# A change to a kernel

A Trainium2 kernel in raw Bass. Each change is traced through the code before it is run; then its result is given, and at the end why.

## The inputs

From the reference program:

~~~python
kernel_name = 'mk_decoder_preln_d2_seqx_r8_7674d2'
~~~

The reference program's inputs, by name, type and shape:

~~~text
x: float32 [16, 64, 256]
ctx_2048: float32 [16, 64, 256]
pos_BxS2: int32 [16, 64]
itok_BxS_4096_4607: int32 [16, 64]
mask_BxS2_ik0: int32 [16, 64]
L0_attn_Wqkv_w: float32 [768, 256]
L0_attn_Wqkv_b: float32 [768]
L0_attn_out_w: float32 [256, 256]
L0_attn_out_b: float32 [256]
L0_xattn_Wq: float32 [256, 256]
L0_xattn_bq: float32 [256]
L0_xattn_Wk: float32 [256, 256]
L0_xattn_bk: float32 [256]
L0_xattn_Wv: float32 [256, 256]
L0_xattn_bv: float32 [256]
L0_xattn_Wo: float32 [256, 256]
L0_xattn_bo: float32 [256]
L0_xattn_ln_gamma: float32 [256]
L0_xattn_ln_beta: float32 [256]
L0_xattn_residual_scale: float32 []
L0_ffn_norm_w: float32 [256]
L0_ffn_gate_w: float32 [32, 256]
L0_ffn_w13: float32 [32, 256, 256]
L0_ffn_w2: float32 [32, 128, 256]
L0_ffn_shared_gate_w: float32 [256, 128]
L0_ffn_shared_up_w: float32 [256, 128]
L0_ffn_shared_down_w: float32 [128, 256]
L1_attn_w_qkv: float32 [768, 256]
L1_attn_w_o: float32 [256, 256]
L1_xattn_Wq: float32 [2048, 256]
L1_xattn_Wk: float32 [512, 256]
L1_xattn_Wv: float32 [512, 256]
L1_xattn_Wo: float32 [256, 2048]
L1_xattn_q_norm_w: float32 [128]
L1_xattn_k_norm_w: float32 [128]
L1_ffn_gate_w: float32 [64, 256]
L1_ffn_gu_w: float32 [64, 128, 256]
L1_ffn_dp_w: float32 [64, 256, 64]
L1_ffn_sh_gate_w: float32 [64, 256]
L1_ffn_sh_up_w: float32 [64, 256]
L1_ffn_sh_down_w: float32 [256, 64]
L1_ffn_sh_gate1_w: float32 [1, 256]
~~~

## The kernel

This version passes the check below. Parts that the changes do not touch are left out, as marked.

~~~python
import numpy as np
import concourse.bass as bass
from concourse import mybir
from contextlib import ExitStack
F32 = mybir.dt.float32
F16 = mybir.dt.float16
BF16 = mybir.dt.bfloat16
I32 = mybir.dt.int32
U32 = mybir.dt.uint32
ALU = mybir.AluOpType
ACT = mybir.ActivationFunctionType
AX = mybir.AxisListType
P = 128
B, S, D = 16, 64, 256
NT = B * S // P
DC = D // P
H = 16
HD = D // H
HG = P // HD
QH = 64 // HD
NP = H // 2
OW = 2 * (HD + 1)
QSCALE = float(HD) ** -0.5
H_UP, W_UP = 32.0, 64.0
PASSES = ((0, 0), (1, 0), (0, 1))
class Store:
# ... lines 27 to 30 left out
    def sb(self, name, shape, dt=F32):
        return self.stack.enter_context(self.nc.sbuf_tensor(name, shape, dt))
# ... lines 33 to 41 left out
    def sems(self, prefix, names):
        return [self.sem(f"{prefix}_{n}") for n in names.split()]
# ... lines 44 to 47 left out
def looped(eng, body, tiles=NT):
    with eng.Fori(0, tiles // 2) as i:
        body(i * 2, 0)
        body(i * 2 + 1, 1)
def skewed(eng, early, mixed, late):
    early(0, 0)
    mixed(0, 0, 1, 1)
    with eng.Fori(0, (NT - 4) // 2) as i:
        mixed(i * 2 + 1, 1, i * 2 + 2, 0)
        mixed(i * 2 + 2, 0, i * 2 + 3, 1)
    mixed(NT - 3, 1, NT - 2, 0)
    mixed(NT - 2, 0, NT - 1, 1)
# ... lines 60 to 74 stand in the diff
        hT = sb(f"{tag}hT", [P, 2, DC, P])
        qT = sb(f"{tag}qT", [P, 2, DC, P])
        KB = sb(f"{tag}KB", [P, DC, QH, P])
        V2 = sb(f"{tag}V2", [P, 2, NP, 2, OW])
        sc = sb(f"{tag}sc", [P, 2, H, S])
        rs = sb(f"{tag}rs", [P, 3, H])
        cn = sb(f"{tag}cn", [P, 2, D])
        cT = sb(f"{tag}cT", [P, 2, DC, P])
# ... lines 83 to 97 stand in the diff
        p_t = ps(f"{tag}pt", [P, 2, 512])
        p_v = ps(f"{tag}pv", [P, 512])
        p_o = ps(f"{tag}po", [P, 512])
        p_qg = p_q[:, 0:D].rearrange("p (g t) -> p g t", g=DC)
        p_kg = p_k[:, 0:D].rearrange("p (g t) -> p g t", g=DC)
        p_h = p_v[:, D:2 * D].rearrange("p (c t) -> p c t", c=DC)
        p_tp = p_t[:, :, :].rearrange("p a (n t) -> p (a n) t", t=P)
        p_sc = p_s[:, :, :].rearrange("p a (h k) -> p (a h) k", k=S)
        p_st = p_s[:, :, :].rearrange("p a (n t) -> p a n t", t=P)
        O = p_o[:, 0:NP * OW].rearrange("p (h d) -> p h d", d=HD + 1)
        (var_ok, rstd_ok, hn_ok, turned, hT_ok, qk_ok, q_out, k_out, v_ok, v_out, s_ok, s_out,
         exp_ok, pt_ok, pt_out, o_ok, o_out, ct_ok, ct_out, proj_ok, zeroed, dve_step, max_ok,
         dvar_ok, drstd_ok, r_step, l_step, res_ok, pool_step, ready, xb_ok) = m.sems(
            tag, "var_ok rstd_ok hn_ok turned hT_ok qk_ok q_out k_out v_ok v_out s_ok s_out"
                 " exp_ok pt_ok pt_out o_ok o_out ct_ok ct_out proj_ok zeroed dve_step max_ok"
                 " dvar_ok drstd_ok r_step l_step res_ok pool_step ready xb_ok")
        block = m.stack.enter_context(nc.Block())
        if ahead:
            block.sync(ahead)
# ... lines 117 to 124 stand in the diff
                col = par * (HD + 1) + HD
                pool.memset(V2[64 * par:64 * par + 64, :, :, :, col:col + 1], 1.0).then_inc(zeroed, 1)
            def root(n):
                u = n % 2
                pool.wait_ge(var_ok, n + 1)
# ... lines 130 to 177 stand in the diff
                act.wait_ge(turned, n + 1)
                act.activation(hT[:, n % 2, :, :], p_h, ACT.Copy).then_inc(hT_ok, 1)
            def q_copy(n):
                u = n % 2
                act.wait_ge(qk_ok, n + 1)
                if causal:
# ... lines 184 to 195 stand in the diff
                    ins = act.activation(sc[:, u, h, :], p_sc[:, h, :], ACT.Exp, bias=nb[:, h:h + 1], scale=QSCALE)
                ins.then_inc(exp_ok, 1)
            def pt_copy(n):
                act.wait_ge(pt_ok, n + 1)
                act.activation(PT[:, n % 2, :, :], p_tp, ACT.Copy).then_inc(pt_out, 1)
# ... lines 201 to 254 stand in the diff
                                  start=True, stop=False, skip_group_check=True)
# ... lines 256 to 262 stand in the diff
                                                KB[rows, g, :, ts], start=not causal, stop=True, skip_group_check=causal)
                        else:
                            for par in range(2):
                                for r in range(2):
                                    rows = slice(64 * r, 64 * r + 64)
                                    ins = pe.matmul(p_st[S * par:S * par + S, r, 2 * g:2 * g + 2, ts],
                                                    qT[rows, u, g, ts], KB[rows, g, par:QH:2, ts], start=True, stop=True)
                ins.then_inc(s_ok, 1)
            def turn_probs(n):
                pe.wait_ge(exp_ok, n + 1)
                for j in range(NP):
# ... lines 274 to 280 stand in the diff
                    pe.wait_ge(res_ok, n)
                E = sc[:, u, :, :].rearrange("p (a c) k -> p a (c k)", c=2)
                for j in range(NP):
                    pr = pair_of(j)
                    for b in range(2):
                        lhs = (E if cross else PT[:, u, :, :])[:, j, S * b:S * b + S]
                        ins = pe.matmul(p_o[S * b:S * b + S, OW * pr:OW * pr + OW], lhs, V2[:, u, pr, b, :], start=True, stop=True)
                ins.then_inc(o_ok, 1)
            def turn_ctx(n):
                pe.wait_ge(o_out, n + 1)
                for c in range(DC):
                    ins = pe.transpose(p_o[:, P * c:P * c + P], cn[:, n % 2, P * c:P * c + P], ident[:, :])
                ins.then_inc(ct_ok, 1)
# ... lines 294 to 335 stand in the diff
                dve.tensor_scalar(mv[:, u, 2:3], mv[:, u, 1:2], 1e-5, None, ALU.add).then_inc(var_ok, 1)
# ... lines 337 to 343 stand in the diff
                    src, mask = bcast(p_kg[:, g, :], 1, QH), bcast(hmask[:, :], 2, P)
# ... lines 345 to 351 stand in the diff
                dve.wait_ge(v_ok, n + 1)
                for b in range(2):
                    for par in range(2):
                        src = p_v[S * b:S * b + S, 0:D].rearrange("p (n a d) -> p n a d", a=2, d=HD)[:, :, par, :]
                        dst_ = V2[64 * par:64 * par + 64, u, :, b, par * (HD + 1):par * (HD + 1) + HD]
# ... lines 357 to 373 stand in the diff
                dve.tensor_reduce(mx[:, :], p_sc, AX.X, ALU.max).then_inc(max_ok, 1)
                dve.wait_ge(max_ok, n + 1)
# ... lines 376 to 444 stand in the diff
    return 16 * len(pairs)
XH, KVH, XD = 16, 4, 128
XSCALE = float(1.0 / np.sqrt(np.float32(XD)))
RH = XD // 2
KEYS = 2 * S
NTAB = B + NT
TWO_PI = 6.283185307179586
PI_A = float(np.frombuffer(np.array([np.float32(TWO_PI).view(np.uint32) & 0xFFFF8000], np.uint32).tobytes(), np.float32)[0])
PI_B = float(np.frombuffer(np.array([np.float32(TWO_PI - PI_A).view(np.uint32) & 0xFFFF8000], np.uint32).tobytes(), np.float32)[0])
PI_C = float(np.float32(TWO_PI - PI_A - PI_B))
ROUND = 12582912.0
PI_MAX = 3.1415925
class Split:
    COLS = DC * (XH + 2 * KVH) * XD
    def __init__(self, g, loaded):
        self.raw = g.sb("xraw", [P, self.COLS])
        self.parts = g.sb("xparts", [P, 2, self.COLS], F16)
        self.loaded, self.high_ok, self.low_ok = loaded, g.sem("xw_high_ok"), g.sem("xw_low_ok")
    def share(self, n):
        return bass.ds(n * (self.COLS // NT), self.COLS // NT)
    def high(self, act, n):
        if type(n) is int and n == 0:
            act.wait_ge(self.loaded, 64)
        act.activation(self.parts[:, 0, self.share(n)], self.raw[:, self.share(n)], ACT.Copy, scale=W_UP)
        act.activation(self.raw[:, self.share(n)], self.raw[:, self.share(n)], ACT.Copy, scale=W_UP).then_inc(self.high_ok, 1)
    def low(self, pool, n):
        pool.wait_ge(self.high_ok, n + 1)
        pool.tensor_tensor(self.parts[:, 1, self.share(n)], self.raw[:, self.share(n)], self.parts[:, 0, self.share(n)],
                           ALU.subtract).then_inc(self.low_ok, 1)
# ... lines 474 to 477 left out
class RopeTables:
    def __init__(self, g, a, room):
# ... lines 480 to 489 left out
        self.loaded, self.step, self.trig, self.made = (g.sem(f"tab_{n}") for n in ("loaded", "step", "trig", "made"))
        self.steps = 0
# ... lines 492 to 496 left out
    def then(self, dve, ins):
        self.steps += 1
        ins.then_inc(self.step, 1)
        dve.wait_ge(self.step, self.steps)
    def angles(self, dve):
        ang, turns = self.ang[:, :, :], self.turns[:, :, :]
        dve.wait_ge(self.loaded, 64)
# ... lines 504 to 537 left out
def attention128(nc, C, w):
    x, ident, neghalf, ctxT = C["x"], C["ident"], C["neghalf"], C["ctxT"]
    tc, ts = C["rope"].tab_c, C["rope"].tab_s
    m = Store(nc)
    NSQ = XH + 2 * KVH
    with m.stack:
        sb, ps = m.sb, m.ps
        wq, wk, wv, wo, loaded = (w[k] for k in ("wq", "wk", "wv", "wo", "loaded"))
        st = sb("xst", [P, 2, 6])
        mv = sb("xmv", [P, 2, 4])
        hn = sb("xhn", [P, 2, D])
# ... lines 549 to 559 left out
        E = sb("xE", [P, XH, KEYS])
        mx = sb("xmx", [P, XH])
        nb = sb("xnb", [P, XH])
        sm = sb("xsm", [P, XH])
        rc = sb("xrc", [P, XH])
        PT = sb("xPT", [P, 2, 4, P])
# ... lines 566 to 569 left out
        p_o = [ps(f"xpo{i}", [P, 512]) for i in range(2)]
        (stat_ok, var_ok, rstd_ok, hn_ok, ctx_ok, r_ok, sq_ok, rope_ok, v_out, add_ok, ms_ok, sr_ok, ss_ok,
         scaled, t_ok, t_out, s_ok, max_ok, nb_ok, exp_ok, rc_ok, e_ok, o_ok, o_out, proj_ok, x_ok, high_ok, chigh_ok) = m.sems(
# ... lines 573 to 586 left out
        def _(pool):
            def root(n, u):
                pool.wait_ge(var_ok, n + 1)
                pool.tensor_tensor(mv[:, u, 3:4], mv[:, u, 2:3], neghalf[:, 0:1], ALU.pow).then_inc(rstd_ok, 1)
            def add(n, k):
                pool.wait_ge(rope_ok, n * 6 + k + 1)
                blk = qr[:, 4 * k:4 * k + 4, :]
                pool.tensor_tensor(blk, blk, t2[:, k % 2, :, :], ALU.add).then_inc(add_ok, 1)
# ... lines 595 to 617 left out
        def _(act):
            def turned(j, dst, src):
                act.wait_ge(t_ok, j + 1)
                act.activation(dst, src, ACT.Copy).then_inc(t_out, 1)
            def own(t):
                return t.rearrange("p c (b k) -> p c b k", b=2)
            def h_out(n, u, j, bank):
                act.wait_ge(t_ok, j + 1)
                act.activation(hs[:, u, 0, :, :], p_t[bank][:, 0:DC, :], ACT.Copy, scale=H_UP)
                act.activation(kv[:, u, 0, :, :, S:KEYS], own(p_t[bank][:, 0:DC, :]), ACT.Copy, scale=H_UP).then_inc(high_ok, 1)
                act.activation(kv[:, u, 0, :, :, 0:S], own(ctxT[:, :, bass.ds(n * P, P)]), ACT.Copy, scale=H_UP).then_inc(chigh_ok, 1)
# ... lines 629 to 637 left out
            def v_copy(n, u, k):
                act.wait_ge(r_ok, n * 8 + k + 1)
                act.activation(V[:, u, (k - 5) // 2, :, :], p_r[k % 2][:, :, :], ACT.Copy, scale=1.0 / (H_UP * W_UP)).then_inc(v_out, 1)
            def exps(n, k):
# ... lines 642 to 646 left out
                ins.then_inc(exp_ok, 1)
            def pt_copy(n, k, j, bank):
                turned(j, PT[:, k % 2, :, :], p_t[bank][:, :, :])
            def o_copy(n, u, k):
                act.wait_ge(o_ok, n * 4 + k + 1)
                act.activation(OT[:, 8 * (k % 2):8 * (k % 2) + 8, k // 2, :],
                               p_o[(u + k) % 2][:, :].rearrange("p (h q) -> p h q", q=S), ACT.Copy).then_inc(o_out, 1)
# ... lines 654 to 715 left out
        def _(pe):
            def turn_h(n, u, j, bank):
                pe.wait_ge(hn_ok, n + 1)
# ... lines 719 to 735 left out
            def scores(n, k):
                b, half = k // 2, k % 2
                pe.wait_ge(exp_ok, n * 4 + max(k - 1, 0))
# ... lines 739 to 749 left out
            def pv(n, u, k, j):
# ... lines 751 to 755 left out
                if k == 0:
                    pe.wait_ge(v_out, n * 2 + 2)
# ... lines 758 to 761 left out
            def project(n, u, quarter):
                if quarter == 0:
                    pe.wait_ge(o_out, n * 4 + 4)
                for h in range(4 * quarter, 4 * quarter + 4):
                    ins = pe.matmul(p_o[u][:, 0:D], OT[:, h, :, :].rearrange("p b q -> p (b q)"), wo[:, h, :],
                                    start=(h == 0), stop=(h == XH - 1))
                if quarter == 3:
                    ins.then_inc(proj_ok, 1)
# ... lines 770 to 775 left out
            pe.wait_ge(loaded, 64)
# ... lines 777 to 851 left out
        def _(dve):
            def tile_of(n):
                return x[:, bass.ds(n, 1), :].rearrange("p a d -> p (a d)")
            def norm_a(n, u):
                dve.bn_stats(st[:, u, :], tile_of(n))
                dve.drain()
                dve.bn_aggr(mv[:, u, 0:2], st[:, u, :]).then_inc(stat_ok, 1)
                dve.wait_ge(stat_ok, n + 1)
                dve.tensor_scalar(mv[:, u, 2:3], mv[:, u, 1:2], 1e-5, None, ALU.add).then_inc(var_ok, 1)
            def norm_b(n, u):
                dve.wait_ge(rstd_ok, n + 1)
                dve.tensor_scalar(hn[:, u, :], tile_of(n), mv[:, u, 0:1], mv[:, u, 3:4], ALU.subtract, ALU.mult).then_inc(hn_ok, 1)
            def low(n, u, bank):
                own = lambda t: t.rearrange("p c (b k) -> p c b k", b=2)
                dve.wait_ge(high_ok, n + 1)
                dve.scalar_tensor_tensor(hs[:, u, 1, :, :], p_t[bank][:, 0:DC, :], H_UP, hs[:, u, 0, :, :], ALU.mult, ALU.subtract)
                dve.scalar_tensor_tensor(kv[:, u, 1, :, :, S:KEYS], own(p_t[bank][:, 0:DC, :]), H_UP, kv[:, u, 0, :, :, S:KEYS],
                                         ALU.mult, ALU.subtract).then_inc(t_out, 1)
                dve.wait_ge(chigh_ok, n + 1)
                dve.scalar_tensor_tensor(kv[:, u, 1, :, :, 0:S], own(ctxT[:, :, bass.ds(n * P, P)]), H_UP, kv[:, u, 0, :, :, 0:S],
                                         ALU.mult, ALU.subtract).then_inc(ctx_ok, 1)
            def rope(n, i):
                k = RING[i]
                src, blk = p_r[k % 2], qr[:, 4 * i:4 * i + 4, :]
# ... lines 876 to 881 left out
                dve.tensor_reduce(ss[:, 4 * i:4 * i + 4], sq[:, i % 2, :, :], AX.X, ALU.add).then_inc(ss_ok, 1)
# ... lines 883 to 887 left out
            def mean_square(n, part):
                dve.wait_ge(ss_ok, n * 6 + (4, 6)[part])
                dve.tensor_scalar(sv[:, RMS[part]], ss[:, RMS[part]], 1.0 / XD, 1e-6 * (H_UP * W_UP) ** 2, ALU.mult, ALU.add).then_inc(ms_ok, 1)
# ... lines 891 to 895 left out
            def maxes(n, k):
                c = slice(4 * k, 4 * k + 4)
                dve.wait_ge(s_ok, n * 4 + k + 1)
                dve.tensor_reduce(mx[:, c], p_s[k % 2][:, :, :], AX.X, ALU.max).then_inc(max_ok, 1)
                dve.wait_ge(max_ok, n * 4 + k + 1)
                dve.tensor_scalar(nb[:, c], mx[:, c], -XSCALE, None, ALU.mult).then_inc(nb_ok, 1)
            def normalise(n, k):
                c = slice(4 * k, 4 * k + 4)
                dve.wait_ge(exp_ok, n * 4 + k + 1)
                dve.reciprocal(rc[:, c], sm[:, c]).then_inc(rc_ok, 1)
                dve.wait_ge(rc_ok, n * 4 + k + 1)
                dve.tensor_tensor(E[:, c, :], E[:, c, :], bcast(rc[:, c], 2, KEYS), ALU.mult).then_inc(e_ok, 1)
            def residual(n, u):
                dve.wait_ge(proj_ok, n + 1)
                dve.tensor_tensor(tile_of(n), tile_of(n), p_o[u][:, 0:D], ALU.add).then_inc(x_ok, 1)
# ... lines 911 to 976 left out
def moe_dense(nc, C, a, out):
# ... lines 978 to 980 left out
    with m.stack:
# ... lines 982 to 996 left out
        with r.stack:
            gate = r.sb("m1gate", [P, DC, E1 + 1])
            st = r.sb("m1st", [P, NT, 6])
            mv = r.sb("m1mv", [P, NT, 2])
            ve = r.sb("m1ve", [P, NT])
            rstd = r.sb("m1rstd", [P, NT])
            hn = r.sb("m1hn", [P, 2, D])
            hT = r.sb("m1hT", [P, 2, DC, P])
# ... lines 1005 to 1021 left out
            with nc.Block() as block:
                @block.sync
                def _(sp):
# ... lines 1025 to 1032 left out
                def _(pool):
# ... lines 1034 to 1039 left out
                def _(act):
# ... lines 1041 to 1063 left out
                def _(pe):
                    def turn(n, u):
                        pe.wait_ge(hn_ok, n + 1)
                        if type(n) is not int or n >= 2:
                            pe.wait_ge(lo_ok, n - 1)
                        for c in range(DC):
                            ins = pe.transpose(p_t[u][:, c, :], hn[:, u, P * c:P * c + P], ident[:, :])
                        ins.then_inc(t_ok, 1)
# ... lines 1072 to 1090 left out
                def _(dve):
# ... lines 1092 to 1106 left out
                    def low(n, u):
                        dve.wait_ge(hi_ok, n + 1)
                        cols = bass.ds(n * P, P)
                        dve.scalar_tensor_tensor(hs[:, 1, :, cols], p_t[u][:, :, :], H_UP, hs[:, 0, :, cols],
                                                 ALU.mult, ALU.subtract).then_inc(lo_ok, 1)
# ... lines 1112 to 1138 left out
        with e.stack:
# ... lines 1140 to 1162 left out
            with nc.Block() as block:
                @block.sync
                def _(sp):
# ... lines 1166 to 1178 left out
                    rows = out.rearrange("(n p) d -> p n d", p=P)
# ... lines 1180 to 1184 left out
                def _(pool):
# ... lines 1186 to 1190 left out
                def _(act):
# ... lines 1192 to 1218 left out
                def _(pe):
# ... lines 1220 to 1258 left out
                def _(dve):
# ... lines 1260 to 1289 left out
SLOTS = E0 * CAP
ST = CAP // P
DROPPED = 2.0 ** 20
NROWS = 3
class SlotRows:
    def __init__(self, g, C, rope):
        self.C, self.rope = C, rope
        self.w4 = g.sb("w4", [P, NT, K0])
        self.slot = g.sb("slot", [P, 2, NT, K0], U32)
        self.rows = g.sb("rows", [P, NROWS, K0, D])
        self.fetched = [g.sem(f"fetched{u}") for u in range(NROWS)]
        self.summed = g.sem("summed")
    def fetch(self, pool, n):
        if n >= NROWS:
            pool.wait_ge(self.summed, K0 * (n - NROWS + 1))
        for k in range(K0):
            pool.indirect_dma_start(self.rows[:, n % NROWS, k, :], None, self.C["slots_out"],
                                    bass.IndirectOffsetOnAxis(ap=self.slot[:, 0, n, k:k + 1], axis=0),
                                    bounds_check=SLOTS - 1, oob_is_err=False).then_inc(self.fetched[n % NROWS], 16)
    def add(self, dve, n):
        xt = self.C["x"][:, n, :]
# ... lines 1311 to 1314 left out
def moe_slots(nc, C, a, rows):
# ... lines 1316 to 1319 left out
    with m.stack:
# ... lines 1321 to 1352 left out
        with r.stack:
# ... lines 1354 to 1357 left out
            before = r.sb("m0before", [P, P])
            ones = r.sb("m0ones", [P, P])
            st = r.sb("m0st", [P, NT, 6])
            mv = r.sb("m0mv", [P, NT, 2])
# ... lines 1362 to 1365 left out
            hn = r.sb("m0hn", [P, NT, D])
            hT = r.sb("m0hT", [P, 2, DC, P])
# ... lines 1368 to 1387 left out
            with nc.Block() as block:
                @block.sync
                def _(sp):
# ... lines 1391 to 1399 left out
                def _(pool):
# ... lines 1401 to 1407 left out
                    pool.tensor_tensor(ws[:, 1, :], rs_[:, :], ws[:, 0, :], ALU.subtract).then_inc(sl_ok, 1)
# ... lines 1409 to 1411 left out
                    pool.wait_ge(C["zero_ok"], 16)
# ... lines 1413 to 1416 left out
                def _(act):
                    def inputs(n, u):
                        act.wait_ge(t_ok, n + 1)
                        act.activation(hT[:, u, :, :], p_t[u][:, :, :], ACT.Copy).then_inc(hT_ok, 1)
# ... lines 1421 to 1424 left out
                    def high(w, raw, done):
                        act.activation(w, raw, ACT.Copy, scale=W_UP)
                        act.activation(raw, raw, ACT.Copy, scale=W_UP).then_inc(done, 1)
# ... lines 1428 to 1444 left out
                def _(pe):
                    def turn(n, u):
                        pe.wait_ge(h2_ok, n + 1)
                        if type(n) is not int or n >= 2:
                            pe.wait_ge(lo_ok, n - 1)
                        for c in range(DC):
                            ins = pe.transpose(p_t[u][:, c, :], h2[:, bass.ds(n, 1), P * c:P * c + P].rearrange("p a d -> p (a d)"), ident[:, :])
                        ins.then_inc(t_ok, 1)
                    def route(n, u):
                        pe.wait_ge(hT_ok, n + 1)
# ... lines 1455 to 1470 left out
                    pe.wait_ge(loaded, 64)
# ... lines 1472 to 1480 left out
                def _(dve):
# ... lines 1482 to 1488 left out
                    dve.tensor_scalar(ve[:, :], mv[:, :, 1], 1e-5, None, ALU.add).then_inc(var_ok, 1)
                    dve.wait_ge(rstd_ok, 1)
                    dve.tensor_tensor(ms[:, :], mv[:, :, 1], rstd[:, :], ALU.mult).then_inc(step, 1)
# ... lines 1492 to 1494 left out
                    dve.tensor_scalar(ms[:, :], ms[:, :], 1e-6, None, ALU.add).then_inc(ms_ok, 1)
                    def norm(n, u):
                        dve.tensor_scalar(hn[:, bass.ds(n, 1), :].rearrange("p a d -> p (a d)"),
                                          x[:, bass.ds(n, 1), :].rearrange("p a d -> p (a d)"),
                                          mv[:, bass.ds(n, 1), 0:1].rearrange("p a b -> p (a b)"), rstd[:, bass.ds(n, 1)],
                                          ALU.subtract, ALU.mult).then_inc(hn_ok, 1)
                        dve.wait_ge(rr_ok, 1)
                        dve.wait_ge(hn_ok, n + 1)
# ... lines 1503 to 1505 left out
                    def low(n, u):
                        dve.wait_ge(hi_ok, n + 1)
                        cols = bass.ds(n * P, P)
                        dve.scalar_tensor_tensor(hs[:, 1, :, cols], p_t[u][:, :, :], H_UP, hs[:, 0, :, cols],
                                                 ALU.mult, ALU.subtract).then_inc(lo_ok, 1)
# ... lines 1511 to 1515 left out
                    def choose(g):
# ... lines 1517 to 1522 left out
                        dve.tensor_tensor(df[:, tiles, :], top[:, tiles, 0:K0], top[:, tiles, 0:1].to_broadcast([P, HT, K0]),
                                          ALU.subtract).then_inc(df_ok, 1)
# ... lines 1525 to 1554 left out
                    dve.wait_ge(loaded, 64)
# ... lines 1556 to 1563 left out
        with e.stack:
# ... lines 1565 to 1593 left out
            with nc.Block() as block:
                @block.sync
                def _(sp):
# ... lines 1597 to 1624 left out
                def _(pool):
# ... lines 1626 to 1637 left out
                def _(act):
# ... lines 1639 to 1670 left out
                def _(pe):
# ... lines 1672 to 1692 left out
                    def turn(k, u):
                        pe.wait_ge(xin[u], (k - u) * 8 + 16)
                        if type(k) is not int or k >= 2:
                            pe.wait_ge(xl_ok, k - 1)
                        for c in range(DC):
                            for s in range(ST):
                                ins = pe.transpose(p_x[u][:, c, P * s:P * s + P], xg[:, u, s, P * c:P * c + P], ident[:, :])
                        ins.then_inc(xt_ok, 1)
# ... lines 1701 to 1736 left out
                def _(dve):
# ... lines 1738 to 1749 left out
                    def x_low(k, u):
                        dve.wait_ge(xh_ok, k + 1)
                        dve.scalar_tensor_tensor(xs[:, u, 1, :, :], p_x[u][:, :, :], H_UP, xs[:, u, 0, :, :],
                                                 ALU.mult, ALU.subtract).then_inc(xl_ok, 1)
# ... lines 1754 to 1757 left out
                    def a_low(k, u):
                        dve.wait_ge(ah_ok, k + 1)
                        dve.tensor_tensor(ap[:, u, 1, :], ac[:, u, :], ap[:, u, 0, :], ALU.subtract).then_inc(al_ok, 1)
                    rope.angles(dve)
                    for q in range(NCH):
# ... lines 1763 to 1768 left out
                        dve.tensor_tensor(sap[:, q, 1, :], sac[:, q, :], sap[:, q, 0, :], ALU.subtract).then_inc(sal_ok, 1)
                    for n in range(NT):
                        dve.wait_ge(sy_ok, n + 1)
                        dve.scalar_tensor_tensor(x[:, n, :], p_y[n % 2][:, 0, :], 1.0 / W_UP, x[:, n, :],
                                                 ALU.mult, ALU.add).then_inc(sx_ok, 1)
# ... lines 1774 to 1789 left out
def decoder(nc, a, out):
    g = Store(nc, last=True)
    with g.stack:
        C = {"x": g.sb("x", [P, NT, D]), "ident": g.sb("ident", [P, P]), "hmask": g.sb("hmask", [P, QH]),
# ... lines 1794 to 1796 left out
        C["slots_in"] = nc.dram_tensor("slots_in", [SLOTS, D], F32, kind="Internal").ap()
        C["slots_out"] = nc.dram_tensor("slots_out", [SLOTS, D], F32, kind="Internal").ap()
        C["zero_ok"] = zero_ok = g.sem("zero_ok")
# ... lines 1800 to 1802 left out
        def weights(g, tag, names, rows):
            w = {k: g.sb(f"{tag}_{k}", [P, DC, D]) for k in ("wq", "wk", "wv", "wo")}
# ... lines 1805 to 1808 left out
            w["loaded"], w["count"] = g.sem(f"{tag}_loaded"), 16 * len(pairs)
            return w, pairs
        w_a1, load_a1 = weights(g, "a1", (), ())
        w_x = {"wo": g.sb("xwo", [P, XH, D]), "loaded": g.sem("x_loaded")}
        split = Split(g, w_x["loaded"])
        load_x = [(w_x["wo"][:, :, :], a["x_wo"])]
        for k, first, heads in (("wq", 0, XH), ("wk", XH, KVH), ("wv", XH + KVH, KVH)):
            w_x[k], dst = split.block(first, heads)
            load_x.append((dst, a[f"x_{k}"]))
        first = Store(nc)
        w_a0, load_a0 = weights(first, "a0", ("bq", "bk"), ("bv", "bo"))
        w_c0, load_c0 = weights(first, "c0", ("bq", "bk"), ("bv", "bo", "gamma", "beta"))
        with nc.Block() as block:
            @block.sync
            def _(sp):
                n = moved(sp, in_sem, [
                    (C["x"][:, :, :], a["x"]), (C["ident"][:, :], a["ident"]), (C["hmask"][:, :], a["hmask"]),
                    (C["cmask"][:, :], a["cmask"]), (mi[:, :], a["mask"]), (C["rs"][:, :], a["rs"].to_broadcast([P, 1]))])
                moved(sp, w_a0["loaded"], load_a0)
                sp.wait_ge(in_sem, n)
            @block.vector
            def _(dve):
                dve.memset(zeros[:, :], 0.0).then_inc(zeroed, 1)
                dve.memset(C["neghalf"][:, :], -0.5)
                dve.wait_ge(in_sem, 16 * 6)
                dve.tensor_scalar(C["hi"][:, :], mi[:, :], 0.5, 100.0 / QSCALE, ALU.is_gt, ALU.mult).then_inc(mask_ok, 1)
                dve.wait_ge(mask_ok, 1)
                dve.tensor_scalar(C["hi"][:, :], C["hi"][:, :], -50.0 / QSCALE, None, ALU.add).then_inc(mask_ok, 1)
                dve.tensor_scalar(C["rs"][:, :], C["rs"][:, :], 0.0, 0.3, ALU.max, ALU.min).then_inc(mask_ok, 1)
                dve.wait_ge(mask_ok, 3)
# ... lines 1839 to 1855 stand in the diff
    import concourse.bacc as bacc
    from concourse.bass_utils import run_bass_kernel_spmd as run
    nc = bacc.Bacc("TRN2", target_bir_lowering=False, num_devices=1)
    v = {k: np.asarray(t) for k, t in inputs.items()}
    def chunked(t):
        return t.reshape(t.shape[0] // P, P, -1).transpose(1, 0, 2)
    def column(t):
        return t.reshape(DC, P).T
    arrays = {
        "x": v["x"].reshape(NT, P, D).transpose(1, 0, 2),
        "ctxT": chunked(v["ctx_2048"].reshape(B * S, D).T),
        "mask": np.concatenate([v["mask_BxS2_ik0"].T] * 2),
        "rs": v["L0_xattn_residual_scale"].reshape(1, 1),
        "ident": np.eye(P, dtype=np.float32),
        "hmask": (np.arange(P)[:, None] % 64 // HD == np.arange(QH)).astype(np.float32),
        "cmask": np.where(np.arange(S) > np.arange(P)[:, None] % S, np.float32(-1e9 / QSCALE), np.float32(0)),
    }
    for tag, qkv, bias, wo, bo in (("a0", "L0_attn_Wqkv_w", "L0_attn_Wqkv_b", "L0_attn_out_w", "L0_attn_out_b"),
                                   ("a1", "L1_attn_w_qkv", None, "L1_attn_w_o", None)):
        for i, n in enumerate("qkv"):
            arrays[f"{tag}_w{n}"] = chunked(v[qkv][D * i:D * i + D].T)
            if bias:
                part = v[bias][D * i:D * i + D]
                arrays[f"{tag}_b{n}"] = part.reshape(1, D) if n == "v" else column(part)
        arrays[f"{tag}_wo"] = chunked(v[wo].T)
# ... lines 1881 to 1919 left out
~~~

## The check

Each version is built for the chip and then run in the instruction-level simulator with its race detector on. The run must end, and the outputs must be finite and agree with the reference within bounds. A version can fail by a data race, a semaphore race, a deadlock, NaN or inf, wrong values, a read of memory that it has not written, or a refusal by the build. The simulator fills memory that was never written with NaN and refuses most reads of bytes that still belong to an earlier tile.

## Change 1, to the kernel above

~~~diff
--- before.py
+++ after.py
@@ -60,15 +60,18 @@
     late(NT - 1, 1)
 def there(n, count=NT):
     return type(n) is not int or 0 <= n < count
-def attention16(nc, C, tag, kind, w, ahead=None, slots=None, split=None):
-    cross, causal, biased = kind == "cross", kind == "causal", kind == "self"
+def attention16(nc, C, tag, segments, ahead=None, slots=None, split=None):
+    TILES = NT * len(segments)
+    CROSS = NT * [k for k, _ in segments].index("cross") if segments[-1][0] == "cross" else TILES
+    causal, biased = segments[0][0] == "causal", segments[0][0] == "self"
     x, ident, hmask, neghalf, ctxT = C["x"], C["ident"], C["hmask"], C["neghalf"], C["ctxT"]
     m = Store(nc)
     with m.stack:
         sb, ps = m.sb, m.ps
-        wq, wk, wv, wo, loaded, nload = (w[k] for k in ("wq", "wk", "wv", "wo", "loaded", "count"))
-        bq, bk = w.get("bq"), w.get("bk")
-        bv, bo, gamma, beta = (w.get(k) for k in ("bv", "bo", "gamma", "beta"))
+        def of(n, name):
+            return segments[n // NT][1][name]
+        def crossed(n):
+            return n >= CROSS
         st = sb(f"{tag}st", [P, 2, 6])
         mv = sb(f"{tag}mv", [P, 2, 4])
         hn = sb(f"{tag}hn", [P, 2, D])
@@ -83,15 +86,14 @@
         if causal:
             ident16 = sb(f"{tag}ident16", [P, P], BF16)
             cmask16 = sb(f"{tag}cmask16", [P, HG, S], BF16)
-        if cross:
+        if CROSS < TILES:
             dl = sb(f"{tag}dl", [P, 2, D])
             rsbo = sb(f"{tag}rsbo", [P, D])
             dst = sb(f"{tag}dst", [P, 6])
             dmv = sb(f"{tag}dmv", [P, 2, 4])
-        else:
-            mx = sb(f"{tag}mx", [P, H])
-            nb = sb(f"{tag}nb", [P, H])
-            PT = sb(f"{tag}PT", [P, 2, NP, P])
+        mx = sb(f"{tag}mx", [P, H])
+        nb = sb(f"{tag}nb", [P, H])
+        PT = sb(f"{tag}PT", [P, 2, NP, P])
         p_q = ps(f"{tag}pq", [P, 512])
         p_k = ps(f"{tag}pk", [P, 512])
         p_s = ps(f"{tag}ps", [P, 2, 512])
@@ -117,8 +119,14 @@
         def pair_of(j):
             r, g, i = j // 4, j // 2 % 2, j % 2
             return 4 * g + 2 * r + i
+        def wait_loaded(eng, n):
+            if n % NT == 0:
+                w = segments[n // NT][1]
+                eng.wait_ge(w["loaded"], w["count"])
         @block.gpsimd
         def _(pool):
+            if slots:
+                slots.fetch(pool, 1)
             pool.memset(V2[:, :, :, :, :], 0.0).then_inc(zeroed, 1)
             pool.wait_ge(zeroed, 1)
             for par in range(2):
@@ -130,48 +138,44 @@
                 pool.tensor_tensor(mv[:, u, 3:4], mv[:, u, 2:3], neghalf[:, 0:1], ALU.pow).then_inc(rstd_ok, 1)
             def shift(n):
                 pool.wait_ge(hn_ok, n + 1)
-                pool.tensor_tensor(x[:, n, :], x[:, n, :], (beta if cross else bo)[:, :], ALU.add).then_inc(xb_ok, 1)
+                pool.tensor_tensor(x[:, n % NT, :], x[:, n % NT, :], of(n, "beta" if crossed(n) else "bo")[:, :], ALU.add).then_inc(xb_ok, 1)
             def droot(n):
-                u = n % 2
-                pool.wait_ge(dvar_ok, n + 1)
+                u, i = n % 2, n - CROSS
+                pool.wait_ge(dvar_ok, i + 1)
                 pool.tensor_tensor(dmv[:, u, 3:4], dmv[:, u, 2:3], neghalf[:, 0:1], ALU.pow).then_inc(drstd_ok, 1)
-                pool.wait_ge(drstd_ok, n + 1)
+                pool.wait_ge(drstd_ok, i + 1)
                 pool.wait_ge(xb_ok, n + 1)
-                xt, d = x[:, n, :], dl[:, u, :]
+                xt, d = x[:, i, :], dl[:, u, :]
                 for k, (dst_, src, other, op) in enumerate((
                         (d, d, dmv[:, u, 0:1].to_broadcast([P, D]), ALU.subtract), (d, d, dmv[:, u, 3:4].to_broadcast([P, D]), ALU.mult),
-                        (d, d, gamma[:, :], ALU.mult), (xt, xt, d, ALU.add))):
+                        (d, d, of(n, "gamma")[:, :], ALU.mult), (xt, xt, d, ALU.add))):
                     pool.tensor_tensor(dst_, src, other, op).then_inc(pool_step, 1)
-                    pool.wait_ge(pool_step, n * 4 + k + 1)
+                    pool.wait_ge(pool_step, i * 4 + k + 1)
             if slots:
                 pool.wait_ge(zeroed, 3)
-                for n in range(1, NROWS):
-                    slots.fetch(pool, n)
                 for n in range(NT):
                     root(n)
-                    if n + NROWS < NT:
-                        slots.fetch(pool, n + NROWS)
+                    if n + 2 < NT:
+                        slots.fetch(pool, n + 2)
                         if n < 4:
                             slots.rope.product(pool, (2, 3, 6, 7)[n])
                 for i in (0, 1, 4, 5):
                     slots.rope.product(pool, i)
-            elif biased:
-                for n in range(NT):
+            else:
+                for n in range(2):
                     root(n)
+                    wait_loaded(pool, n)
                     shift(n)
-            else:
-                root(0)
-                root(1)
-                shift(0)
-                shift(1)
-                for n in range(NT):
-                    if n + 2 < NT:
+                for n in range(TILES):
+                    if n + 2 < TILES:
                         root(n + 2)
+                        wait_loaded(pool, n + 2)
                         shift(n + 2)
-                    split.low(pool, n)
-                    if n >= 1:
+                    if crossed(n):
+                        split.low(pool, n - CROSS)
+                    if crossed(n - 1):
                         droot(n - 1)
-                droot(NT - 1)
+                droot(TILES - 1)
         @block.scalar
         def _(act):
             def h_out(n):
@@ -184,12 +188,13 @@
                     act.activation(qT[:, u, :, :], p_qg, ACT.Copy).then_inc(q_out, 1)
                 else:
                     for g in range(DC):
-                        ins = act.activation(qT[:, u, g, :], p_qg[:, g, :], ACT.Identity, bias=(bk if cross else bq)[:, g:g + 1])
+                        bias = of(n, "bk" if crossed(n) else "bq")
+                        ins = act.activation(qT[:, u, g, :], p_qg[:, g, :], ACT.Identity, bias=bias[:, g:g + 1])
                     ins.then_inc(q_out, 1)
             def exps(n):
                 u = n % 2
                 act.wait_ge(s_out, n + 1)
-                if cross:
+                if crossed(n):
                     act.activation(sc[:, u, :, :], sc[:, u, :, :], ACT.Exp, scale=QSCALE).then_inc(exp_ok, 1)
                     return
                 for h in range(H):
@@ -201,54 +206,60 @@
             def ct_copy(n):
                 act.wait_ge(ct_ok, n + 1)
                 act.activation(cT[:, n % 2, :, :], p_o[:, 0:D].rearrange("p (c t) -> p c t", c=DC), ACT.Copy).then_inc(ct_out, 1)
-            act.wait_ge(loaded, nload)
+            wait_loaded(act, 0)
             h_out(0)
+            h_out(1)
             q_copy(0)
-            h_out(1)
-            if split:
-                split.high(act, 0)
-            for n in range(NT):
+            for n in range(TILES):
                 exps(n)
-                if n + 1 < NT:
+                if n + 1 < TILES:
+                    wait_loaded(act, n + 1)
                     q_copy(n + 1)
                 if n >= 1:
                     ct_copy(n - 1)
-                if not cross:
+                if not crossed(n):
                     pt_copy(n)
-                if n + 2 < NT:
+                if n + 2 < TILES:
                     h_out(n + 2)
-                if split and n + 1 < NT:
-                    split.high(act, n + 1)
-            ct_copy(NT - 1)
+                if crossed(n):
+                    split.high(act, n - CROSS)
+            ct_copy(TILES - 1)
         @block.tensor
         def _(pe):
             def turn(n):
                 pe.wait_ge(hn_ok, n + 1)
-                if n >= 1:
+                if n == 1:
+                    pe.wait_ge(hT_ok, 1)
+                elif n >= 2:
                     pe.wait_ge(v_out, n)
                 for c in range(DC):
                     ins = pe.transpose(p_h[:, c, :], hn[:, n % 2, P * c:P * c + P], ident[:, :])
                 ins.then_inc(turned, 1)
             def source(n, c):
-                return ctxT[:, c, P * n:P * n + P] if cross else hT[:, n % 2, c, :]
+                return ctxT[:, c, P * (n - CROSS):P * (n - CROSS) + P] if crossed(n) else hT[:, n % 2, c, :]
             def qk(n):
                 pe.wait_ge(hT_ok, n + 1)
-                for out, weight, own in ((p_kg, wq if cross else wk, True), (p_qg, wk if cross else wq, not cross)):
+                cross = crossed(n)
+                for out, weight, own in ((p_kg, of(n, "wq" if cross else "wk"), True), (p_qg, of(n, "wk" if cross else "wq"), not cross)):
                     for g in range(DC):
                         for c in range(DC):
                             src = hT[:, n % 2, c, :] if own else source(n, c)
                             ins = pe.matmul(out[:, g, :], weight[:, c, P * g:P * g + P], src, start=(c == 0), stop=(c == DC - 1))
                 ins.then_inc(qk_ok, 1)
             def values(n):
+                if n == 0:
+                    pe.wait_ge(hT_ok, 2)
+                elif n == 1:
+                    pe.wait_ge(v_out, 1)
                 for c in range(DC):
-                    ins = pe.matmul(p_v[:, 0:D], source(n, c), wv[:, c, :], start=(c == 0), stop=(c == DC - 1))
+                    ins = pe.matmul(p_v[:, 0:D], source(n, c), of(n, "wv")[:, c, :], start=(c == 0), stop=(c == DC - 1))
                 ins.then_inc(v_ok, 1)
             def scores(n):
                 u = n % 2
                 pe.wait_ge(q_out, n + 1)
                 pe.wait_ge(k_out, n + 1)
                 if n >= 1:
-                    pe.wait_ge(s_out if cross else exp_ok, n)
+                    pe.wait_ge(s_out if crossed(n - 1) else exp_ok, n)
                 if causal:
                     for r in range(2):
                         pe.matmul(p_s[:, r, :], ident16[:, :], cmask16[:, :, :].rearrange("p h k -> p (h k)"),
@@ -256,7 +267,7 @@
                 for g in range(DC):
                     for b in range(2):
                         ts = slice(S * b, S * b + S)
-                        if not cross:
+                        if not crossed(n):
                             for r in range(2):
                                 rows = slice(64 * r, 64 * r + 64)
                                 ins = pe.matmul(p_s[S * b:S * b + S, r, 256 * g:256 * g + 256], qT[rows, u, g, ts],
@@ -274,7 +285,7 @@
                     ins = pe.transpose(p_tp[:, j, :], sc[:, n % 2, 2 * j:2 * j + 2, :].rearrange("p a k -> p (a k)"), ident[:, :])
                 ins.then_inc(pt_ok, 1)
             def pv(n):
-                u = n % 2
+                u, cross = n % 2, crossed(n)
                 pe.wait_ge(exp_ok if cross else pt_out, n + 1)
                 pe.wait_ge(v_out, n + 1)
                 if n >= 1:
@@ -294,42 +305,45 @@
             def project(n):
                 pe.wait_ge(ct_out, n + 1)
                 for c in range(DC):
-                    ins = pe.matmul(p_o[:, D:2 * D], cT[:, n % 2, c, :], wo[:, c, :], start=(c == 0), stop=(c == DC - 1))
+                    ins = pe.matmul(p_o[:, D:2 * D], cT[:, n % 2, c, :], of(n, "wo")[:, c, :], start=(c == 0), stop=(c == DC - 1))
                 ins.then_inc(proj_ok, 1)
-            pe.wait_ge(loaded, nload)
+            wait_loaded(pe, 0)
             pe.wait_ge(zeroed, 3)
             if causal:
                 pe.wait_ge(ready, 1)
             turn(0)
+            turn(1)
             qk(0)
             values(0)
-            turn(1)
             scores(0)
-            for n in range(NT):
-                if n + 1 < NT:
+            for n in range(TILES):
+                if n + 1 < TILES:
+                    wait_loaded(pe, n + 1)
                     qk(n + 1)
                 if n >= 1:
                     turn_ctx(n - 1)
-                if n + 1 < NT:
+                if n + 1 < TILES:
                     values(n + 1)
-                if not cross:
+                if not crossed(n):
                     turn_probs(n)
                 if n >= 1:
                     project(n - 1)
-                if n + 1 < NT:
+                if n + 1 < TILES:
                     scores(n + 1)
-                if n + 2 < NT:
+                if n + 2 < TILES:
                     turn(n + 2)
                 pv(n)
-            turn_ctx(NT - 1)
-            project(NT - 1)
+            turn_ctx(TILES - 1)
+            project(TILES - 1)
         @block.vector
         def _(dve):
             def norm_a(n):
                 u = n % 2
                 if slots:
                     slots.add(dve, n)
-                dve.bn_stats(st[:, u, :], x[:, n, :])
+                if n >= NT:
+                    dve.wait_ge(res_ok, n - NT + 1)
+                dve.bn_stats(st[:, u, :], x[:, n % NT, :])
                 dve.drain()
                 dve.bn_aggr(mv[:, u, 0:2], st[:, u, :]).then_inc(dve_step, 1)
                 dve.wait_ge(dve_step, n + 1)
@@ -337,7 +351,7 @@
             def norm_b(n):
                 u = n % 2
                 dve.wait_ge(rstd_ok, n + 1)
-                dve.tensor_scalar(hn[:, u, :], x[:, n, :], mv[:, u, 0:1], mv[:, u, 3:4], ALU.subtract, ALU.mult).then_inc(hn_ok, 1)
+                dve.tensor_scalar(hn[:, u, :], x[:, n % NT, :], mv[:, u, 0:1], mv[:, u, 3:4], ALU.subtract, ALU.mult).then_inc(hn_ok, 1)
             def k_mask(n):
                 dve.wait_ge(qk_ok, n + 1)
                 for g in range(DC):
@@ -345,7 +359,7 @@
                     if causal:
                         ins = dve.tensor_tensor(KB[:, g, :, :], src, mask, ALU.mult)
                     else:
-                        ins = dve.scalar_tensor_tensor(KB[:, g, :, :], src, (bq if cross else bk)[:, g:g + 1], mask, ALU.add, ALU.mult)
+                        ins = dve.scalar_tensor_tensor(KB[:, g, :, :], src, of(n, "bq" if crossed(n) else "bk")[:, g:g + 1], mask, ALU.add, ALU.mult)
                 ins.then_inc(k_out, 1)
             def v_copy(n):
                 u = n % 2
@@ -357,17 +371,17 @@
                         if causal:
                             ins = dve.tensor_copy(dst_, src)
                         else:
-                            bias = bv[S * b:S * b + S, :].rearrange("p (n a d) -> p n a d", a=2, d=HD)[:, :, par, :]
+                            bias = of(n, "bv")[S * b:S * b + S, :].rearrange("p (n a d) -> p n a d", a=2, d=HD)[:, :, par, :]
                             ins = dve.tensor_tensor(dst_, src, bias, ALU.add)
                 ins.then_inc(v_out, 1)
             def soft(n):
                 u = n % 2
                 dve.wait_ge(s_ok, n + 1)
-                if cross:
+                if crossed(n):
                     E = sc[:, u, :, :].rearrange("p (r a c) k -> p r a (c k)", r=2, c=2)
                     for b in range(2):
                         ts = slice(S * b, S * b + S)
-                        ins = dve.tensor_scalar(E[:, :, :, ts], p_st[:, :, :, ts], -50.0 / QSCALE, C["hi"][:, 2 * n + b:2 * n + b + 1],
+                        ins = dve.tensor_scalar(E[:, :, :, ts], p_st[:, :, :, ts], -50.0 / QSCALE, C["hi"][:, 2 * (n - CROSS) + b:2 * (n - CROSS) + b + 1],
                                                 ALU.max, ALU.min)
                     ins.then_inc(s_out, 1)
                     return
@@ -376,69 +390,68 @@
                 dve.tensor_scalar(nb[:, :], mx[:, :], -QSCALE, None, ALU.mult).then_inc(s_out, 1)
             def o_norm(n):
                 u, sums = n % 2, O[:, :, HD]
+                before = n + 2 * max(n - CROSS, 0)
                 dve.wait_ge(o_ok, n + 1)
-                steps = 5 if cross else 1
+                if crossed(n):
+                    dve.tensor_copy(rs[:, 1, :], sums).then_inc(r_step, 1)
+                    dve.wait_ge(r_step, before + 1)
+                    dve.scalar_tensor_tensor(rs[:, 2, :], rs[:, 1, :], 1e-8, rs[:, 1, :], ALU.mult, ALU.add).then_inc(r_step, 1)
+                    dve.wait_ge(r_step, before + 2)
+                    before += 2
+                    sums = rs[:, 2, :]
                 dve.reciprocal(rs[:, 0, :], sums).then_inc(r_step, 1)
-                dve.wait_ge(r_step, n * steps + 1)
-                if cross:
-                    dve.tensor_tensor(rs[:, 1, :], sums, rs[:, 0, :], ALU.mult).then_inc(r_step, 1)
-                    dve.wait_ge(r_step, n * steps + 2)
-                    dve.tensor_scalar(rs[:, 1, :], rs[:, 1, :], 1e-8, None, ALU.add).then_inc(r_step, 1)
-                    dve.wait_ge(r_step, n * steps + 3)
-                    dve.reciprocal(rs[:, 2, :], rs[:, 1, :]).then_inc(r_step, 1)
-                    dve.wait_ge(r_step, n * steps + 4)
-                    dve.tensor_tensor(rs[:, 0, :], rs[:, 0, :], rs[:, 2, :], ALU.mult).then_inc(r_step, 1)
-                    dve.wait_ge(r_step, n * steps + 5)
+                dve.wait_ge(r_step, before + 1)
                 dve.tensor_tensor(cn[:, u, :].rearrange("p (h d) -> p h d", d=HD), O[:, :, 0:HD], bcast(rs[:, 0, :], 2, HD),
                                   ALU.mult).then_inc(o_out, 1)
             def residual(n):
-                u, proj = n % 2, p_o[:, D:2 * D]
+                u, proj, i = n % 2, p_o[:, D:2 * D], n - CROSS
                 dve.wait_ge(proj_ok, n + 1)
-                if cross:
-                    if n >= 2:
-                        dve.wait_ge(pool_step, (n - 1) * 4)
+                if crossed(n):
+                    if i >= 2:
+                        dve.wait_ge(pool_step, (i - 1) * 4)
                     dve.scalar_tensor_tensor(dl[:, u, :], proj, C["rs"][:, 0:1], rsbo[:, :], ALU.mult, ALU.add).then_inc(res_ok, 1)
                     dve.wait_ge(res_ok, n + 1)
                     dve.bn_stats(dst[:, :], dl[:, u, :])
                     dve.drain()
                     dve.bn_aggr(dmv[:, u, 0:2], dst[:, :]).then_inc(l_step, 1)
-                    dve.wait_ge(l_step, n + 1)
+                    dve.wait_ge(l_step, i + 1)
                     dve.tensor_scalar(dmv[:, u, 2:3], dmv[:, u, 1:2], 1e-5, None, ALU.add).then_inc(dvar_ok, 1)
                     return
                 if biased:
                     dve.wait_ge(xb_ok, n + 1)
                 dve.tensor_tensor(x[:, n, :], x[:, n, :], proj, ALU.add).then_inc(res_ok, 1)
-            dve.wait_ge(loaded, nload)
+            wait_loaded(dve, 0)
             dve.wait_ge(zeroed, 3)
             if causal:
                 dve.tensor_copy(ident16[:, :], ident[:, :])
                 dve.tensor_copy(cmask16[:, :, :], bcast(C["cmask"][:, :], 1, HG)).then_inc(ready, 1)
-            if cross:
-                dve.tensor_scalar(rsbo[:, :], bo[:, :], C["rs"][:, 0:1], None, ALU.mult).then_inc(ready, 1)
-                dve.wait_ge(ready, 1)
             norm_a(0)
             norm_b(0)
+            norm_a(1)
+            norm_b(1)
             k_mask(0)
             v_copy(0)
-            norm_a(1)
-            norm_b(1)
             soft(0)
-            for n in range(NT):
+            for n in range(TILES):
                 if n >= 1:
                     o_norm(n - 1)
-                if n + 2 < NT:
+                if n + 2 < TILES:
                     norm_a(n + 2)
-                if n + 1 < NT:
+                if n + 1 < TILES:
+                    wait_loaded(dve, n + 1)
+                    if n + 1 == CROSS:
+                        dve.tensor_scalar(rsbo[:, :], of(n + 1, "bo")[:, :], C["rs"][:, 0:1], None, ALU.mult).then_inc(ready, 1)
+                        dve.wait_ge(ready, 1)
                     k_mask(n + 1)
                     v_copy(n + 1)
-                if n + 2 < NT:
+                if n + 2 < TILES:
                     norm_b(n + 2)
                 if n >= 1:
                     residual(n - 1)
-                if n + 1 < NT:
+                if n + 1 < TILES:
                     soft(n + 1)
-            o_norm(NT - 1)
-            residual(NT - 1)
+            o_norm(TILES - 1)
+            residual(TILES - 1)
 def moved(sp, done, pairs):
     for dst, src in pairs:
         sp.dma_start(dst, src).then_inc(done, 16)
@@ -1839,17 +1852,16 @@
         def ahead(sp):
             sp.dma_start(C["ctxT"][:, :, :], a["ctxT"]).then_inc(w_c0["loaded"], 16)
             moved(sp, w_c0["loaded"], load_c0)
-            w_c0["count"] += 16
             sp.dma_start(C["slots_in"].rearrange("(p a s) d -> p a (s d)", p=P, a=16), bcast(zeros[:, :], 1, 16)).then_inc(zero_ok, 16)
             moved(sp, w_a1["loaded"], load_a1)
             moved(sp, w_x["loaded"], load_x)
+        w_c0["count"] += 16
         with first.stack:
-            attention16(nc, C, "a0", "self", w_a0, ahead=ahead)
-            attention16(nc, C, "c0", "cross", w_c0, split=split)
+            attention16(nc, C, "a0", (("self", w_a0), ("cross", w_c0)), ahead=ahead, split=split)
         rows = SlotRows(g, C, RopeTables(g, a, split.raw))
         C["rope"] = rows.rope
         moe_slots(nc, C, a, rows)
-        attention16(nc, C, "a1", "causal", w_a1, slots=rows)
+        attention16(nc, C, "a1", (("causal", w_a1),), slots=rows)
         attention128(nc, C, w_x)
         moe_dense(nc, C, a, out)
 def kernel(**inputs):
~~~

### Trace

1. Hunks in order.
 - Signature: `kind, w` become `segments`; `TILES`, `CROSS`, `of`, `crossed` are new.
 - Buffers: `dl`, `rsbo`, `dst`, `dmv` now coexist with `mx`, `nb`, `PT`.
 - `wait_loaded` is new.
 - Pool: `fetch(1)` first, `fetch(n + 2)` in the loop, one merged self/cross loop with `split.low(n - CROSS)`, `droot(n - 1)`.
 - ACT: `h_out(1)` before `q_copy(0)`; `split.high(n - CROSS)` at the end of a cross trip.
 - PE: `turn(1)` before `qk(0)`; new `hT_ok` and `v_out` waits around bank `p_v`; `scores` picks its wait by `crossed(n - 1)`.
 - DVE: `x[:, n % NT]`, a `res_ok` wait in `norm_a`, `rsbo` made mid-loop, a new denominator chain on `rs` and `r_step`, `i = n - CROSS` counts.
 - Decoder: one call for a0 and c0; `count += 16` outside `ahead`.

2. Constants. For (self, cross), TILES=16 and CROSS=8. For causal alone, the last kind is not cross, so CROSS=TILES=8 and `crossed` is never true, `crossed(-1)` included. `dl` and `dmv` are then undefined, but `droot` sits in the non-slots branch. Remaining uses of the old names: `lhs = (E if cross ...)` has a local `cross` in `pv`; `qk` sets its own. `w_a0` supplies bq, bk, bv, bo; `of(n, "beta")` and `of(n, "gamma")` are reached only for n>=8, where `w_c0` has them.

3. Prologue liveness. DVE: `norm_a(0)`, `norm_b(0)` needs rstd_ok 1, then `norm_a(1)`, `norm_b(1)`. Pool: `root(0)`, `shift(0)` on hn_ok 1, `root(1)` on var_ok 2, `shift(1)` on hn_ok 2. PE: `turn(0)`; `turn(1)` on hn_ok 2 and hT_ok 1. ACT: `h_out(0)` on turned 1, then `h_out(1)` on turned 2. Each is produced upstream without needing a later item, so there is no cycle.

4. Does bank `p_v` see ACT and PE at once? `p_h` is its upper half. `turn(1)` waits hT_ok 1, so `h_out(0)` has finished reading. `values(0)` waits hT_ok 2, so `h_out(1)` has finished. `values(1)` waits v_out 1, which covers `v_copy(0)`. `turn(2)` waits v_out 2; `values(2)` follows `qk(2)`, which waits hT_ok 3. Mid trip n=7: `qk(8)` waits hT_ok 9, `values(8)` follows `turn(8)` with its v_out 8, and `turn(9)` waits v_out 9. The collision rule of the Trainium skill's PSUM page (two engines in one bank and quadrant) is respected here.

5. Does `hn` get overwritten early? `norm_b(n + 2)` follows `k_mask(n + 1)`, which waits qk_ok n+2; PE did `turn(n)` before that. `hT`: `h_out(n + 2)` waits turned n+3, after `values(n)`. `V2[u]`: `v_copy(n + 1)` waits v_ok n+2, after `pv(n - 1)`.

6. Segment boundary in `sc` and `p_s`. `scores(8)` takes exp_ok 8 because `crossed(7)` is false: `exps(7)` read PSUM directly. `scores(9)` takes s_out 9, the end of the DVE copy. `soft(8)` writes sc[0], last read by `turn_probs(6)`; it waits s_ok 9, and `scores(8)` follows `turn_probs(7)` on PE. `soft(9)` writes sc[1], last read by `turn_probs(7)`, also earlier. `soft(10)` waits s_ok 11, after `pv(8)`, which waited exp_ok 9. In-order matmul completion carries these.

7. `x` at the boundary. `norm_a(8)` runs in trip 6 and waits res_ok 1; `residual(0)` ran in trip 1 after xb_ok 1. `norm_a(15)`, trip 13, waits res_ok 8, from `residual(7)` in trip 8. `shift(8)` adds beta to x[0] only after hn_ok 9. `droot(8)` waits xb_ok 9 and writes x[0] again on Pool. Each tile is ordered.

8. Counters. `o_norm(7)`: before=7, wait 8. `o_norm(8)`: before=8, waits 9, 10, then 11. `o_norm(9)`: before=9+2=11, matching three increments each. `residual(10)`: i=2, wait pool_step 4, which is all of `droot(8)`. `droot(15)`: i=7, dvar_ok 8, pool_step 29 to 32. `l_step` counts i+1. `max_ok` is used only for n 0..7. `res_ok` gets one increment per tile in both kinds.

9. Values. The old form is (1/s)/(s·(1/s)+1e-8), the new 1/(s+1e-8·s): equal up to rounding. `tensor_copy` reads PSUM fp32 into SBUF; the `scalar_tensor_tensor` works in SBUF. Both are legal on VectorE, and every dependent pair has its r_step wait, as the VectorE page demands for same-engine read after write.

10. Is a cross weight used before it lands? PE, ACT and DVE call `wait_loaded(…, 8)` before `qk(8)`, `q_copy(8)`, `k_mask(8)`; Pool before `shift(8)`. Count is 16 per pair plus 16 for ctxT, and SP issues all of those. `rsbo` is made at n=7 after that wait and first read by `residual(8)` in trip 9.

11. `p_o`: `pv(n)` waits res_ok n, so `residual(n - 1)` has read the projection; `turn_ctx(n - 1)` waits o_out n; `project(n - 1)` waits ct_out n. These run unchanged through n=8.

12. Split. ACT makes shares 0..7 in trips 8..15; Pool `low(i)` waits high_ok i+1. Could Pool holding at `low(0)` starve DVE of `root(11)`? `high(0)` needs `loaded` 64, which SP's x weight loads bring, and `h_out(10)`, thus `turn(10)`, whose `root(10)` Pool has already done. `droot(n - 1)` needs `residual(n - 1)` in DVE trip n, whose own `norm_b(n + 2)` has its root earlier. No cycle.

13. Slots. `fetch(1)` targets rows[1]; in the loop fetch 2..7 go out at n=0..5. `fetch(3)` waits summed K0, met since `root(1)` follows `add(1)`. `norm_a(2)` needs only fetch 2, after `root(0)`. Products keep n<4. Fetch 0 is in lines left out, as before.

14. Space. The block adds about 3.2 KiB over the old self block; visible sums give roughly 152 KiB of about 208. PSUM stays at 8 banks.

15. Forecast: no fault found. The riskiest new access is `turn(1)`/`values(0)` inside bank `p_v` beside ACT's copies, closed by `pe.wait_ge(hT_ok, 1)` and `pe.wait_ge(hT_ok, 2)`; the next is `norm_a(8)` on x, closed by the `res_ok` wait.

Verdict before the run: it passes the check (chance of passing: 90 in 100).

### Result

The version passed the check. It also gave the right result on a Trainium2 chip.

## Why change 1 passed

A near version failed with a data race:

~~~text
RaceCondition: Single-core race (core 0)
READ(c0_beta) without proper synchronization with prior op WRITE(c0_beta) that updates c0_loaded to 176, but this READ only waited on c0_loaded >= 0. The prior op is SDMA packets on HWDGE queue of SP (qSPDynamicHW) engines 0,1,2,3,4,5,6,7,8,9,10,11,12,13,14,15 (#24 on engine 0).
Prior Instruction I-103 :  SP DMACopy out=[dt.float32@c0_beta_set:[[256, 128], [1, 256]]] in=[dt.float32@in_c0_beta_set:[[0, 128], [1, 256]]] queue=qSPDynamicHW mode=Copy oob_is_err=True cce_op=AluOpType.bypass single_packet=False ant_dge_precooked=True  update:S[c0_loaded]+=16
[cut]
~~~

From that version to this one:

~~~diff
--- before.py
+++ after.py
@@ -165,8 +165,10 @@
                 for n in range(2):
                     root(n)
+                    wait_loaded(pool, n)
                     shift(n)
                 for n in range(TILES):
                     if n + 2 < TILES:
                         root(n + 2)
+                        wait_loaded(pool, n + 2)
                         shift(n + 2)
                     if crossed(n):
~~~

The place most easily broken is Pool's first read of the second segment's weights. `shift(8)` reads `of(8, "beta")` in Pool trip 6 and otherwise waits only on `hn_ok` 9. That count comes from DVE's `norm_b(8)` in trip 6. DVE's own `wait_loaded(dve, 8)` comes in trip 7, so `hn_ok` 9 says nothing about `c0_loaded`.

The line `wait_loaded(pool, n + 2)` makes Pool wait for `w_c0["count"]`. That is 16 for ctxT plus 16 for each of ten pairs, 176.

The near version lacks both Pool waits. Its message fits: the DMA of `c0_beta` brings `c0_loaded` to 176, and the READ "only waited on c0_loaded >= 0". The message does not name the reader; it is likely the `tensor_tensor` in `shift(8)`.

Tile 0 differs: `wait_loaded(dve, 0)` precedes `norm_a(0)`, so `hn_ok` 1 already orders the read of `bo`. The kernel before the change was covered the same way for beta, because `dve.wait_ge(loaded, nload)` preceded every norm of the cross call.

The rule comes from the message and the code, and the DMA page agrees: data has landed only once the full semaphore count has arrived. The near version on a chip: not run.

The trace in hindsight. The forecast was right. Step 10 decided it, naming the wait on Pool "before `shift(8)`", though without showing that `hn_ok` 9 gives no cover; step 15 ranked `turn(1)`/`values(0)` as riskiest instead.

Step 14 is false: "about 3.2 KiB". `dl` 2048, `rsbo` 1024, `dst` 24 and `dmv` 32 bytes make 3128 bytes, 3.05 KiB. Its "roughly 152 KiB" is not itemised and some allocations are left out; the built kernel settles that it fits. Step 13's fetch 0 rests on lines left out.

The pass settles liveness around `low(0)` and `droot`, the `p_v` ordering, and the reordered denominator in step 9. The chip result was right as well.

To carry over. When two calls become one loop over segments, check for each engine that its first read of the second segment's DMA-loaded weights follows a wait on that load. A semaphore from another engine covers it if that engine waited on the load before incrementing.
